# A change to a kernel

A Trainium2 kernel in raw Bass for eight cores. Each change is traced through the code before it is run; then its result is given, and at the end why.

## The kernel

This version passes the check below. Parts that the changes do not touch are left out, as marked.

~~~python
from contextlib import ExitStack
import numpy as np
import concourse.bass as bass
from concourse import mybir
ALU = mybir.AluOpType
ACT = mybir.ActivationFunctionType
AX_X = mybir.AxisListType.X
F32 = mybir.dt.float32
F16 = mybir.dt.float16
I16 = mybir.dt.int16
P = 128
WS = 64.0
MAGIC = 12582912.0
FAR = 1e9
HIGH = ((0, 0), (1, 0))
LOW = ((0, 1),)
PASSES = HIGH + LOW
ITERS = 3
BITS = (32, 16, 8, 4, 2)
ALL_BITS = sum(BITS)
def perceiver_program(nc, d, shapes):
    N, D, M, H, DH, E, F = shapes
    C = D // P
    MT = M // P + 1
    MR = MT - 1
    TAIL = M - MR * P
    EMPTY = (TAIL + 31) // 32 * 32
    G = 3 * D
    GC = G // P
# ... lines 30 to 36 stand in the diff
            return ctx.enter_context(nc.sbuf_tensor(name, shape, dt))
        def sem(name):
            return ctx.enter_context(nc.semaphore(name))
        bank = ctx.enter_context(nc.psum_tensor("bank", [P, 8, 512], F32))
# ... lines 41 to 59 left out
        GU, DN = 2 * F * C, F // P * D
        arena1 = sb("arena1", [P, 2 * (GU + DN)])
        X = arena1[:, 0:MT * C * (P + 1)].rearrange("p (t c n) -> p t c n", t=MT, c=C)
        sizes2 = dict(XT16=MT * P * C, wqk=4 * D, wv=C * D, wihT=C * G, whhT=C * G, A16=C * D, wih16=C * G,
                      whh16=C * G)
# ... lines 65 to 69 left out
        XT16 = at["XT16"].bitcast(F16).rearrange("p (a c m) -> p a c m", a=2, c=C)
# ... lines 71 to 77 left out
        A32 = sb("A32", [P, C, D])
        cols = sb("cols", [P, 2 * C + 2 * GC])
        iw_row = sb("iw_row", [P, D])
# ... lines 81 to 83 left out
        ms = sb("ms", [P, MT])
        ms_eps = sb("ms_eps", [P, MT])
        rinv = sb("rinv", [P, MT])
        h32 = sb("h32", [P, ITERS + 1, C * N])
        h_ws = sb("h_ws", [P, C * N])
        h16 = sb("h16", [P, ITERS + 1, 2, C, N], F16)
# ... lines 90 to 103 stand in the diff
        rz = sb("rz", [P, 2 * C, N])
        cand = sb("cand", [P, C * N])
        new = sb("new", [P, C * N])
        keep = sb("keep", [P, C * N])
        mix = sb("mix", [P, C * N])
        zh = sb("zh", [P, C * N])
        g1 = sb("g1", [P, C * N])
# ... lines 111 to 118 stand in the diff
        kT = sb("kT", [P, KC, N])
        pos_tab = sb("pos_tab", [P, N])
        restart = sb("restart", [P, KC, N])
        one_down = sb("one_down", [P, KC, N + 1])
        gu_early = sb("gu_early", [P, LATE, C, C, 2, FH])
        dn_early = sb("dn_early", [P, LATE, F // P, C, P])
        flat_of = [aqk32[:].rearrange("p w c n -> p (w c n)"), arena1[:], arena1[:, GU + DN:],
                   aqk16[:].bitcast(F32).rearrange("p w a c n -> p (w a c n)")]
# ... lines 127 to 134 left out
        def over(words, dt=F32):
            nonlocal base
            part = arena2[:, base:base + words]
            base += words
            return part if dt == F32 else part.bitcast(dt)
# ... lines 140 to 171 left out
        in_x, in_const, in_wqk, in_cols, in_iw, in_wv, in_wih, in_whh = (
            sem(n) for n in ("in_x", "in_const", "in_wqk", "in_cols", "in_iw", "in_wv", "in_wih", "in_whh"))
        in_X = [sem(f"in_X{k}") for k in range(3)]
        in_aqk, in_av, in_wo, in_pos, in_bo, in_gw = (
            sem(n) for n in ("in_aqk", "in_av", "in_wo", "in_pos", "in_bo", "in_gw"))
        in_ex = [sem(f"in_ex{e}") for e in range(E)]
# ... lines 178 to 186 stand in the diff
            sim_full gate_tanh gate_made pads_made tab_made moved picked up_done down_part cope_added
            logit_done p_exp p_done aT_full aT_done
            o_full y_full x3T_done logits_full e2_in e2_out
            up_full th_done sg_done hid_done hT_full hT_done down_done y_done mask_made step""".split()
# ... lines 191 to 200 stand in the diff
         logit_done, p_exp, p_done, aT_full,
         aT_done, o_full, y_full, x3T_done, logits_full, e2_in, e2_out,
# ... lines 203 to 216 stand in the diff
        QP, KP = ([bank[:, 2 * w + g, 0:HN] for g in range(2)] for w in range(2))
        SIM = [bank[:, 4 + g, 0:HN].rearrange("p (t n) -> p t n", n=N) for g in range(2)]
        EP = [bank[:, 6 + g, 0:HN].rearrange("p (t n) -> p t n", n=N) for g in range(2)]
        VP = bank[:, 0, :]
        AT = [bank[:, 2 + g, 0:2 * P] for g in range(2)]
        O = [[bank[:, b, 0:HN // 2] for b in pair] for pair in ((0, 1), (5, 6))]
        Y = bank[:, 4, 0:P]
        UPS = 3
# ... lines 225 to 234 stand in the diff
               for g, (t0, t1) in enumerate(pairs)]
        block = ctx.enter_context(nc.Block())
# ... lines 237 to 242 stand in the diff
            sp.wait_ge(tail_clear, 1)
            sp.dma_start(X[0:TAIL, MR, :, 0:P], d["ctx_tail"]).then_inc(in_X[2], 16)
            sp.dma_start(at["wv"], d["wv"]).then_inc(in_wv, 16)
            sp.dma_start(at["wihT"], d["wihT"]).then_inc(in_wih, 16)
            sp.dma_start(at["whhT"], d["whhT"]).then_inc(in_whh, 16)
            sp.dma_start(aqk32[:], d["aqk"]).then_inc(in_aqk, 16)
            sp.dma_start(av[:], d["av"]).then_inc(in_av, 16)
            sp.dma_start(pos_tab[:], d["pos"]).then_inc(in_pos, 16)
            for h in range(C):
                sp.dma_start(bo[h * N:(h + 1) * N, :], d["bo"][h].broadcast_to([N, P])).then_inc(in_bo, 16)
            sp.dma_start(gw[:], d["gw"]).then_inc(in_gw, 16)
            sp.dma_start(wo[:], d["wo"]).then_inc(in_wo, 16)
            for e in range(E):
                if e == LATE:
                    sp.wait_ge(aw_lo, 2 * C)
                elif e == LATE + 1:
                    sp.wait_ge(h_ready, ITERS + 1)
                elif e == LATE + 3:
                    sp.wait_ge(k_proj, 2)
                sp.dma_start(gu_of(e), d["gu"][e]).then_inc(in_ex[e], 16)
                sp.dma_start(dn_of(e), d["dn"][e]).then_inc(in_ex[e], 16)
            sp.wait_ge(y_done, 1)
            sp.dma_start(d["out"], y_out[:]).then_inc(stored, 16)
            sp.wait_ge(stored, 16)
        @block.gpsimd
        def _(pool):
# ... lines 269 to 276 stand in the diff
            pool.memset(restart[:], -FAR).then_inc(pool_made, 1)
            pool.wait_ge(pool_made, 4)
            pool.memset(one_down[:, :, 0:1], -FAR).then_inc(pool_made, 1)
# ... lines 280 to 284 left out
            def low_weights(k):
                w, c = divmod(k, C)
                pool.wait_ge(aw_hi, k + 1)
# ... lines 288 to 314 stand in the diff
                        low_weights(k)
            ln_scale(1)
            ln_scale(2)
        @block.scalar
# ... lines 319 to 325 stand in the diff
                act.activation(XT16[:, 0, :, t0 * P:t1 * P], XTP[g], ACT.Copy).then_inc(XT_hi, 1)
            def square_rows(t0, t1):
                for t in range(t0, t1):
                    ins = act.activation(junk[:, t].rearrange("p (c n) -> p c n", c=C), X[:, t, :, 0:P], ACT.Square,
                                         accum_out=ms[:, t:t + 1])
                ins.then_inc(ssq_act, 1)
            for c in range(C):
                act.wait_ge(A_scaled, c + 1)
                act.activation(A16[:, 0, c], A32[:, c], ACT.Copy).then_inc(A_hi, 1)
            def high_hh(c):
                act.wait_ge(in_whh, 16)
                act.activation(whh16[:, 0, c], whhT[:, c], ACT.Copy, scale=WS).then_inc(hh_hi, 1)
            def high_ih(c):
                act.wait_ge(ih_full, c + 1)
                act.wait_ge(iw_scaled, 2)
                act.activation(wih16[:, 0, c, 0:512], FOLD[c][0], ACT.Copy, scale=iw_ws[:, c:c + 1])
                act.activation(wih16[:, 0, c, 512:G], FOLD[c][1], ACT.Copy,
                               scale=iw_ws[:, c:c + 1]).then_inc(ih_hi, 1)
# ... lines 344 to 355 stand in the diff
                act.activation(aqk32[:, w, c], aqk32[:, w, c], ACT.Copy, scale=WS).then_inc(aw_scaled, 1)
                act.wait_ge(aw_scaled, k + 1)
                act.activation(aqk16[:, w, 0, c], aqk32[:, w, c], ACT.Copy).then_inc(aw_hi, 1)
# ... lines 359 to 384 stand in the diff
                    act.wait_ge(shifted, 2 * s + k + 1)
                    act.activation(e32[:, t0:t1], e32[:, t0:t1], ACT.Exp,
                                   scale=float(D) ** -0.5).then_inc(exp_done, 1)
                    if s == 0 and k == 0:
# ... lines 389 to 395 stand in the diff
                    for c in range(1, C):
                        high_ih(c)
                    for c in range(C):
# ... lines 399 to 401 left out
                act.wait_ge(uT_full, s + 1)
                act.activation(u16[:, 0], T, ACT.Copy).then_inc(u_hi, 1)
                act.wait_ge(r_full, s + 1)
                act.activation(rz[:, 0:C], R.rearrange("p (c n) -> p c n", n=N), ACT.Tanh,
                               scale=0.5 / WS).then_inc(r_tanh, 1)
                act.wait_ge(z_full, s + 1)
                act.activation(rz[:, C:2 * C], Z.rearrange("p (c n) -> p c n", n=N), ACT.Tanh,
                               scale=0.5 / WS).then_inc(z_tanh, 1)
                act.wait_ge(n_sum, s + 1)
                act.activation(new[:], cand[:], ACT.Tanh, scale=1.0 / WS).then_inc(n_tanh, 1)
            act.wait_ge(ln_turned, 2)
            act.activation(xT16[:, 0], T, ACT.Copy).then_inc(x_split_hi, 1)
            for g in range(2):
                act.wait_ge(q_proj, g + 1)
                act.activation(qT[:, hv[g]], QP[g].rearrange("p (t n) -> p t n", n=N), ACT.Copy,
                               scale=1.0 / WS).then_inc(q_taken, 1)
            def half_gates(g):
                act.wait_ge(sim_full, g + 1)
                act.activation(gate[:, hv[g]], SIM[g], ACT.Tanh, scale=0.5).then_inc(gate_tanh, 1)
            def both_tables(g):
                act.activation(tab[:, 0, hv[g], 0:N], EP[g], ACT.Copy)
                act.activation(tab[:, 1, hv[g], 0:N], EP[g], ACT.Copy).then_inc(tab_made, 1)
# ... lines 424 to 427 left out
            act.activation(gate[:, hv[1]], gate[:, hv[1]], ACT.Copy, bias=-0.5, scale=0.5).then_inc(gate_made, 1)
            both_tables(1)
            def move(g, i):
                cur, first = i % 2, BITS[i]
                act.wait_ge(picked, 2 * i + g + 1)
                act.activation(tab[:, 1 - cur, hv[g], first:], tab[:, cur, hv[g], first:], ACT.Copy).then_inc(moved, 1)
# ... lines 434 to 436 left out
            act.activation(v32, VP, ACT.Copy).then_inc(v_taken, 1)
# ... lines 438 to 441 left out
            for t in range(HT4):
                ins = act.activation(lg[:, t], SIM[0][:, t], ACT.Exp, bias=hmax[:, t:t + 1], accum_out=hsum[:, t:t + 1])
            ins.then_inc(p_exp, 1)
            act.wait_ge(logit_done, 2)
            act.activation(lg[:, HT4:], lg[:, HT4:], ACT.Exp).then_inc(p_exp, 1)
            def take_turned(g):
                act.wait_ge(aT_full, g + 1)
                act.activation(aT[:, 2 * g:2 * g + 2], AT[g].rearrange("p (u n) -> p u n", u=2), ACT.Copy).then_inc(aT_done, 1)
            def take_heads(g):
                act.wait_ge(o_full, g + 1)
                act.activation(oT[:, 0, 2 * g:2 * g + 2], O[g][0].rearrange("p (u n) -> p u n", n=N),
                               ACT.Copy).then_inc(heads_done[g], 1)
# ... lines 454 to 458 left out
            act.activation(x3T, T, ACT.Copy).then_inc(x3T_done, 1)
            def take_hidden(e):
                act.wait_ge(hT_full, e + 1)
                act.activation(hidT[:, e % 2].rearrange("p c n -> p (c n)"), HT[e % 2], ACT.Copy).then_inc(hT_done, 1)
            for e in range(E):
# ... lines 464 to 466 left out
                act.activation(th[:, e % 2], UP[e % UPS][:, 0:FH], ACT.Tanh, scale=0.5).then_inc(th_done, 1)
                if e == 0:
                    act.wait_ge(e2_in, 1)
                    act.activation(top[:, 3:4], top[:, 2:3], ACT.Exp).then_inc(e2_out, 1)
# ... lines 471 to 475 left out
        def _(pe):
            def split(out, stat, mov, first, last, passes=PASSES):
                todo = [(c, a, b) for a, b in passes for c in range(C)]
                for i, (c, a, b) in enumerate(todo):
                    ins = pe.matmul(out, stat(a, c), mov(b, c), start=(first and i == 0),
                                    stop=(last and i == len(todo) - 1))
                return ins
            def idle(b, n):
                for _ in range(n):
                    pe.matmul(bank[:, b, :], idle16[:, 0:P], idle16[:], start=True, stop=True)
# ... lines 486 to 488 left out
            def ln_turn(n):
                pe.wait_ge(ln_done, n + 1)
                pe.transpose(T, xn[:], ident).then_inc(ln_turned, 1)
            pe.wait_ge(idle_made, 1)
            idle(2, 9)
# ... lines 494 to 496 left out
            for c in range(C):
                for o in range(C):
                    last = pe.matmul(bank[:, c, 0:D], wqk[:, 0, o, c * P:(c + 1) * P], wqk[:, 1, o],
                                     start=(o == 0), stop=(o == C - 1))
                last.then_inc(A_full, 1)
            ln_turn(0)
# ... lines 503 to 509 stand in the diff
                                         start=(o == 0), stop=(o == C - 1))
                last.then_inc(ih_full, 1)
            def query(s, passes, ready):
                pe.wait_ge(ready, s + 1)
                if s == 0:
                    pe.wait_ge(A_lo, C)
                for e in range(C):
                    last = split(Q[:, e * N:(e + 1) * N], lambda a, c: A16[:, a, c, e * P:(e + 1) * P],
                                 lambda b, c: h16[:, s, b, c], passes is HIGH and e == 0,
                                 passes is LOW and e == C - 1, passes)
                if passes is LOW:
# ... lines 521 to 527 stand in the diff
                    for t in range(t0, t1):
                        last = pe.transpose(XTP[g][:, c, (t - t0) * P:(t - t0 + 1) * P], X[:, t, c, 0:P], ident)
                last.then_inc(XT_full, 1)
            def state_squares(s):
                pe.wait_ge(hsq_done, s + 1)
                for c in range(C):
                    last = pe.matmul(HMS, hsq[:, c * N:(c + 1) * N], ones[:, 0:1], start=(c == 0), stop=(c == C - 1))
                last.then_inc(ms_full, 1)
            def spread_scale(s):
# ... lines 537 to 553 stand in the diff
                out, to, b0, wide = GATES[gate]
                if s == 0:
                    pe.wait_ge(ident16_done, 1)
                    pe.wait_ge(b_lo, 1)
                    pe.wait_ge(in_whh, 16)
                    pe.wait_ge(h_ws_done, 1)
                else:
                    pe.wait_ge(hh_lo, C)
                for part in range(2):
                    pe.matmul(out.rearrange("p (c n) -> p c n", n=N), ident16[:],
                              bias16[:, part, b0:b0 + wide].unsqueeze(2).broadcast_to([P, wide, N]),
                              start=(part == 0), stop=False)
                for g in range(C):
# ... lines 567 to 571 left out
                    else:
                        split(to[:, g * N:(g + 1) * N], lambda a, c: whh16[:, a, c, col:col + P],
                              lambda b, c: h16[:, s, b, c], False, False)
            def gates_of_update(s):
                def share(out, g0, passes, last):
                    for g in range(C):
                        col = (g0 + g) * P
                        ins = split(out[:, g * N:(g + 1) * N], lambda a, c: wih16[:, a, c, col:col + P],
                                    lambda b, c: u16[:, b, c * N:(c + 1) * N], False, last and g == C - 1, passes)
                    return ins
                pe.wait_ge(u_hi, s + 1)
                share(R, 0, HIGH, False)
                pe.wait_ge(u_lo, s + 1)
                share(R, 0, LOW, True).then_inc(r_full, 1)
                share(NX, 2 * C, PASSES, True).then_inc(n_full, 1)
                if s == 0:
                    gate_of_state(s, 1)
                share(Z, C, PASSES, True).then_inc(z_full, 1)
            def update(s):
# ... lines 591 to 629 stand in the diff
                    gate_of_state(s, 0)
                else:
                    idle(0, 4)
                pe.wait_ge(upd_done, s + 1)
                pe.transpose(T, upd[:], ident).then_inc(uT_full, 1)
# ... lines 635 to 637 left out
                else:
                    idle(0, 2)
                gates_of_update(s)
                idle(0, 6)
            pe.wait_ge(h_ready, ITERS + 1)
            pe.transpose(T, h32[:, ITERS], ident).then_inc(h_turned, 1)
            idle(0, 4)
            ln_means(1)
            idle(0, 7)
            ln_turn(1)
            idle(0, 3)
            pe.wait_ge(x_split_hi, 1)
            pe.wait_ge(x_split_lo, 1)
            pe.wait_ge(aw_lo, 2 * C)
            def project(w, out, g, done):
                for i, t in enumerate(range(g * HT4, (g + 1) * HT4)):
                    last = split(out[g][:, i * N:(i + 1) * N], lambda a, c: aqk16[:, w, a, c, t * P:(t + 1) * P],
# ... lines 655 to 681 left out
            idle(3, 22)
            pe.wait_ge(picked, 7)
            idle(3, 6)
            def into_scores(g, part, last=False):
# ... lines 686 to 710 left out
            def attend_heads(g):
                pe.wait_ge(aT_done, g + 1)
                for u in range(2):
                    for h in range(2):
                        for r in range(2):
                            rows, out = slice(r * N, (r + 1) * N), slice(h * DH, (h + 1) * DH)
                            first = ((2 * g + u) * 2 + h) * DH
# ... lines 718 to 766 left out
            for c in range(C):
                for h in range(C):
                    last = pe.matmul(bank[h * N:(h + 1) * N, 6, 128:128 + E], x3T[:, c * N:(c + 1) * N], gw[:, c],
# ... lines 770 to 781 left out
        def _(dve):
            steps = [0]
            def link(ins):
                steps[0] += 1
                ins.then_inc(step, 1)
# ... lines 787 to 790 left out
            def ln_apply(n, src):
                dve.wait_ge(ln_sums, n + 1)
                dve.tensor_tensor(ln_md[:, n, 0:1], ln_mv[:, n, 0:1], LN[:, 0:1], ALU.subtract)
# ... lines 794 to 798 left out
                dve.tensor_scalar(xn[:], src, ln_md[:, n, 1:2], ln_r[:, n:n + 1], ALU.subtract,
# ... lines 800 to 805 left out
            dve.wait_ge(in_iw, 16)
            dve.tensor_scalar(iw_row[:], iw_row[:], WS, None, ALU.mult).then_inc(iw_scaled, 1)
            dve.wait_ge(in_cols, 16)
            dve.tensor_scalar(iw_ws[:], cols[:, C:2 * C], WS, None, ALU.mult).then_inc(iw_scaled, 1)
            dve.wait_ge(iw_scaled, 2)
            for c in range(C):
                dve.wait_ge(A_full, c + 1)
                dve.scalar_tensor_tensor(A32[:, c], bank[:, c, 0:D], cols[:, c:c + 1], iw_row[:], ALU.mult,
                                         ALU.mult).then_inc(A_scaled, 1)
            dve.wait_ge(ln_turned, 1)
            dve.tensor_copy(h32[:, 0], T).then_inc(h_ready, 1)
            dve.tensor_scalar(h_ws[:], T, WS, None, ALU.mult).then_inc(h_ws_done, 1)
            dve.tensor_copy(h16[:, 0, 0].rearrange("p c n -> p (c n)"), T).then_inc(h16_hi, 1)
            dve.wait_ge(h_ready, 1)
            dve.wait_ge(h16_hi, 1)
            dve.tensor_tensor(h16[:, 0, 1].rearrange("p c n -> p (c n)"), h32[:, 0],
                              h16[:, 0, 0].rearrange("p c n -> p (c n)"), ALU.subtract).then_inc(h16_lo, 1)
# ... lines 823 to 910 stand in the diff
                dve.tensor_scalar(upd[:], U[:, 0:P], rden[:], None, ALU.mult).then_inc(upd_done, 1)
                dve.wait_ge(u_hi, s + 1)
                dve.tensor_tensor(u16[:, 1], T, u16[:, 0], ALU.subtract).then_inc(u_lo, 1)
            def new_state(s):
# ... lines 915 to 924 left out
                dve.scalar_tensor_tensor(h32[:, s + 1], zh[:], 0.5, mix[:], ALU.mult, ALU.add).then_inc(h_ready, 1)
                if s + 1 < ITERS:
                    flat = "p c n -> p (c n)"
                    dve.scalar_tensor_tensor(h16[:, s + 1, 0].rearrange(flat), zh[:], 0.5, mix[:], ALU.mult,
                                             ALU.add).then_inc(h16_hi, 1)
                    dve.wait_ge(h_ready, s + 2)
                    dve.wait_ge(h16_hi, s + 2)
                    dve.tensor_tensor(h16[:, s + 1, 1].rearrange(flat), h32[:, s + 1],
                                      h16[:, s + 1, 0].rearrange(flat), ALU.subtract).then_inc(h16_lo, 1)
            def biases():
# ... lines 935 to 938 left out
                link(dve.tensor_scalar(bias16[:, 0], bias32[:], WS, None, ALU.mult))
                dve.scalar_tensor_tensor(bias16[:, 1], bias32[:], WS, bias16[:, 0], ALU.mult, ALU.subtract).then_inc(b_lo, 1)
            def low_state_weights(c):
                dve.wait_ge(hh_hi, c + 1)
                dve.scalar_tensor_tensor(whh16[:, 1, c], whhT[:, c], WS, whh16[:, 0, c], ALU.mult,
                                         ALU.subtract).then_inc(hh_lo, 1)
            def low_context(g):
                t0, t1 = pairs[g]
                dve.wait_ge(XT_hi, g + 1)
# ... lines 948 to 979 stand in the diff
                        dve.wait_ge(ih_hi, c + 1)
                        dve.scalar_tensor_tensor(wih16[:, 1, c, 0:512], FOLD[c][0], iw_ws[:, c:c + 1],
                                                 wih16[:, 0, c, 0:512], ALU.mult, ALU.subtract)
                        dve.scalar_tensor_tensor(wih16[:, 1, c, 512:G], FOLD[c][1], iw_ws[:, c:c + 1],
                                                 wih16[:, 0, c, 512:G], ALU.mult, ALU.subtract).then_inc(ih_lo, 1)
                take_update(s)
                if s == 0:
                    low_state_weights(0)
                new_state(s)
            dve.wait_ge(h_turned, 1)
            link(dve.tensor_tensor(x1[:], x_in[:], T, ALU.add))
# ... lines 991 to 995 left out
            dve.tensor_tensor(xT16[:, 1], T, xT16[:, 0], ALU.subtract).then_inc(x_split_lo, 1)
            dve.tensor_copy(xT32, T).then_inc(xT32_done, 1)
            for g in range(2):
                dve.wait_ge(k_proj, g + 1)
                dve.tensor_scalar(kT[:, hv[g]], KP[g].rearrange("p (t n) -> p t n", n=N), DH ** -0.5 / WS, None,
# ... lines 1001 to 1103 left out
            dve.tensor_tensor(lg[:, hv[1]], SIM[1], spread_heads(hmax, 1), ALU.subtract).then_inc(logit_done, 1)
# ... lines 1105 to 1127 left out
            dve.tensor_tensor(top[:, 2:3], top[:, 1:2], top[:, 0:1], ALU.subtract).then_inc(e2_in, 1)
# ... lines 1129 to 1149 left out
def kernel(x, ctx_1024, L0_xattn_Wq, L0_xattn_Wk, L0_xattn_Wv, L0_xattn_gru_wih, L0_xattn_gru_whh, L0_xattn_gru_bih,
# ... lines 1151 to 1154 left out
    B, N, D = x.shape
    M = ctx_1024.shape[1]
    DH = L0_attn_pos_emb.shape[0]
    HD = L0_attn_Wq.shape[1]
    H = HD // DH
    E, F = L0_ffn_gate_up_w.shape[0], L0_ffn_down_w.shape[1]
    C, MR, KC, FH = D // P, M // P, HD // P, F // (D // P)
# ... lines 1162 to 1211 left out
~~~

## The check

Each version is built for the chip and then run in the instruction-level simulator with its race detector on. The run must end, and the outputs must be finite and agree with the reference within bounds. A version can fail by a data race, a semaphore race, a deadlock, NaN or inf, wrong values, a read of memory that it has not written, or a refusal by the build. The simulator fills memory that was never written with NaN and refuses most reads of bytes that still belong to an earlier tile.

## Change 1, to the kernel above

~~~diff
--- before.py
+++ after.py
@@ -30,7 +30,6 @@
     KC = H * DH // P
     TA = 512 // N
     FH = F // C
-    ST = 2
     LATE = 4
     with ExitStack() as ctx:
         def sb(name, shape, dt=F32):
@@ -90,14 +89,13 @@
         hsq = sb("hsq", [P, C * N])
         hms = sb("hms", [P, 1])
         hr = sb("hr", [P, 1])
-        rb = sb("rb", [P, N])
+        q_raw = sb("q_raw", [P, C * N])
+        q32 = sb("q32", [P, C * N])
         q16 = sb("q16", [P, 2, C * N], F16)
-        rr = sb("rr", [P, MT, N])
         e32 = sb("e32", [P, MT, N])
         mx = sb("mx", [P, MT])
         shift = sb("shift", [P, MT])
         sm = sb("sm", [P, MT])
-        rw = sb("rw", [P, MT])
         rden = sb("rden", [P, 1])
         upd = sb("upd", [P, P])
         u16 = sb("u16", [P, 2, C * N], F16)
@@ -111,8 +109,6 @@
         aqk32 = sb("aqk32", [P, 2, C, H * DH])
         aqk16 = sb("aqk16", [P, 2, 2, C, H * DH], F16)
         junk = aqk16[:].rearrange("p w a c n -> p (w a c n)")[:, 0:MT * D].rearrange("p (t n) -> p t n", t=MT)
-        sq = aqk16[:].bitcast(F32).rearrange("p w a c n -> p (w a c n)")[:, MT * D // 2:][:, 0:ST * D].rearrange(
-            "p (t c n) -> p t c n", t=ST, c=C)
         av = sb("av", [P, C, 2, H * DH // 2])
         wo = sb("wo", [P, KC, C, P])
         bo = sb("bo", [P, P])
@@ -178,9 +174,9 @@
         stored = sem("stored")
         names = """pool_made tail_clear ident16_done ln_agg ln_sums ln_var_done ln_r_done ln_done ln_turned
             A_full A_scaled A_hi A_lo ih_full ih_hi ih_lo hh_hi hh_lo b_lo iw_scaled
-            idle_made XT_full XT_hi XT_lo ssq_act sq_done ssq_dve ssq_eps rinv_ready rms_done aw_scaled aw_hi aw_lo
-            h_ready h16_hi h16_lo hsq_done ms_full ms_read hr_ready rb_full rb_ready
-            q_full q_hi q_lo sc_full rr_done rr_late sc_read peaked shifted shift_done exp_done summed inverted weighed
+            idle_made xn_dve xn_pool XT_full XT_hi XT_lo ssq_act ssq_eps rinv_ready aw_scaled aw_hi aw_lo
+            h_ready h16_hi h16_lo hsq_done ms_full ms_read hr_ready rb_full
+            q_full q_out q_done q_hi q_lo sc_full peaked shifted shift_done exp_done summed inverted
             a_done h_ws_done U_full upd_done uT_full u_hi u_lo
             r_full n_full z_full r_tanh z_tanh n_sum n_tanh
             h_turned x1b_done x_split_hi x_split_lo xT32_done q_proj k_proj v_proj q_taken k_taken v_taken
@@ -191,10 +187,10 @@
         S = {n: sem(n) for n in names}
         (pool_made, tail_clear, ident16_done, ln_agg, ln_sums, ln_var_done, ln_r_done, ln_done, ln_turned,
          A_full, A_scaled, A_hi, A_lo, ih_full, ih_hi, ih_lo, hh_hi, hh_lo, b_lo, iw_scaled,
-         idle_made, XT_full, XT_hi, XT_lo, ssq_act, sq_done, ssq_dve, ssq_eps, rinv_ready, rms_done, aw_scaled, aw_hi, aw_lo,
-         h_ready, h16_hi, h16_lo, hsq_done, ms_full, ms_read, hr_ready, rb_full, rb_ready,
-         q_full, q_hi, q_lo, sc_full, rr_done, rr_late, sc_read, peaked, shifted, shift_done, exp_done, summed, inverted,
-         weighed, a_done, h_ws_done, U_full, upd_done, uT_full, u_hi, u_lo,
+         idle_made, xn_dve, xn_pool, XT_full, XT_hi, XT_lo, ssq_act, ssq_eps, rinv_ready, aw_scaled, aw_hi, aw_lo,
+         h_ready, h16_hi, h16_lo, hsq_done, ms_full, ms_read, hr_ready, rb_full,
+         q_full, q_out, q_done, q_hi, q_lo, sc_full, peaked, shifted, shift_done, exp_done, summed, inverted,
+         a_done, h_ws_done, U_full, upd_done, uT_full, u_hi, u_lo,
          r_full, n_full, z_full, r_tanh, z_tanh, n_sum, n_tanh,
          h_turned, x1b_done, x_split_hi, x_split_lo, xT32_done, q_proj, k_proj, v_proj, q_taken, k_taken,
          v_taken, sim_full, gate_tanh, gate_made, pads_made, tab_made, moved, picked, up_done, down_part, cope_added,
@@ -203,14 +199,13 @@
          up_full, th_done, sg_done, hid_done, hT_full, hT_done, down_done, y_done, mask_made, step) = (S[n] for n in names)
         heads_done = [sem(f"heads_done{g}") for g in range(2)]
         half_step = [sem(f"half_step{g}") for g in range(2)]
-        SC = bank[:, 0:2, :].rearrange("p b n -> p (b n)")[:, 0:MT * N].rearrange("p (t n) -> p t n", n=N)
         U = bank[:, 2, 0:P + 1]
         R, Z = bank[:, 3, 0:C * N], bank[:, 5, 0:C * N]
         NX, NH = bank[:, 4, 0:C * N], bank[:, 4, C * N:2 * C * N]
-        T, Q = bank[:, 6, 0:P], bank[:, 6, P:P + C * N]
-        FOLD = ((bank[:, 6, :], bank[:, 7, 512 - (G - 512):]), (bank[:, 4, :], bank[:, 5, 0:G - 512]))
+        T, Q = bank[:, 6, 0:P], bank[:, 2, 256:256 + C * N]
+        FOLD = ((bank[:, 6, :], bank[:, 0, 512 - (G - 512):]), (bank[:, 4, :], bank[:, 5, 0:G - 512]))
         LN = bank[:, 7, 0:2]
-        HMS, RB = bank[0:N, 7, 8:9], bank[:, 7, 64:64 + N]
+        HMS, RB = bank[0:N, 6, 256:257], bank[:, 6, 320:320 + N]
         HT4 = KC // 2
         HN = HT4 * N
         hv = [slice(g * HT4, (g + 1) * HT4) for g in range(2)]
@@ -225,10 +220,8 @@
         UP = [bank[:, k, :] for k in range(UPS)]
         HT = [bank[:, 3 + k, 0:C * P] for k in range(2)]
         OUT = bank[:, 5, 0:P]
-        SPREAD_AT = 4
-        halves = ((0, TA), (TA, MT))
         parts = ((0, TA // 2), (TA // 2, TA), (TA, MT))
-        EARLY = 3
+        SC = [bank[:, b, 0:(t1 - t0) * N].rearrange("p (t n) -> p t n", n=N) for b, (t0, t1) in zip((0, 1, 7), parts)]
         pairs = [(t0, min(t0 + 2, MT)) for t0 in range(0, MT, 2)]
         loads = ((0, TA // 2), (TA // 2, TA), (TA, MR))
         XTP = [bank[:, 3 + g % 3, 0:C * (t1 - t0) * P].rearrange("p (c n) -> p c n", c=C)
@@ -237,6 +230,7 @@
         @block.sync
         def _(sp):
             sp.dma_start(x_in[:], d["x"]).then_inc(in_x, 16)
+            sp.dma_start(iw_row[:], d["iw_row"].broadcast_to([P, D])).then_inc(in_iw, 16)
             sp.dma_start(const[:], d["const"]).then_inc(in_const, 16)
             for k, (t0, t1) in enumerate(loads):
                 sp.dma_start(X[:, t0:t1, :, 0:P], d["ctx_main"][:, t0:t1]).then_inc(in_X[k], 16)
@@ -269,8 +263,11 @@
             pool.memset(idle16[:], 0.0).then_inc(idle_made, 1)
             pool.memset(X[:, MR], 0.0).then_inc(tail_clear, 1)
             pool.wait_ge(tail_clear, 1)
-            pool.memset(X[EMPTY:EMPTY + 1, MR, :, P:P + 1], 1e-6 * N * 1e-6 ** 0.5).then_inc(tail_clear, 1)
+            pool.memset(X[EMPTY:EMPTY + 1, MR, :, P:P + 1], 1e-6 * N).then_inc(tail_clear, 1)
             pool.wait_ge(tail_clear, 2)
+            pool.memset(X[0:TAIL, MR, :, P:P + 1], 1.0).then_inc(tail_clear, 1)
+            pool.wait_ge(tail_clear, 3)
+            pool.memset(X[:, 0:MR, :, P:P + 1], 1.0).then_inc(tail_clear, 1)
             pool.memset(minus_half[:], -0.5).then_inc(pool_made, 1)
             pool.memset(ones[:], 1.0).then_inc(pool_made, 1)
             pool.memset(one_down[:], -1.0).then_inc(pool_made, 1)
@@ -288,27 +285,26 @@
                 pool.tensor_tensor(aqk16[:, w, 1, c], aqk32[:, w, c], aqk16[:, w, 0, c],
                                    ALU.subtract).then_inc(aw_lo, 1)
             def row_norms(k):
-                t0, t1 = halves[k]
+                t0, t1 = parts[k]
                 pool.wait_ge(ssq_eps, k + 1)
                 pool.tensor_tensor(rinv[:, t0:t1], ms_eps[:, t0:t1], minus_half[:, t0:t1], ALU.pow).then_inc(rinv_ready, 1)
             ln_scale(0)
             for c in range(C):
                 pool.wait_ge(A_hi, c + 1)
                 pool.tensor_tensor(A16[:, 1, c], A32[:, c], A16[:, 0, c], ALU.subtract).then_inc(A_lo, 1)
-            pool.wait_ge(in_X[2], 32)
-            for t in range(MT - ST, MT):
-                pool.tensor_tensor(sq[:, t - MT + ST], X[:, t, :, 0:P], X[:, t, :, 0:P], ALU.mult).then_inc(sq_done, 1)
+            def normal_pair(k):
+                t0 = parts[k][0] + 2
+                pool.wait_ge(rinv_ready, k + 1)
+                pool.tensor_tensor(X[:, t0:t0 + 2, :, 0:P], X[:, t0:t0 + 2, :, 0:P],
+                                   rinv[:, t0:t0 + 2].unsqueeze(2).unsqueeze(3).broadcast_to([P, 2, C, P]),
+                                   ALU.mult).then_inc(xn_pool, 1)
             for s in range(ITERS):
                 pool.wait_ge(ms_read, s + 1)
                 pool.tensor_tensor(hr[0:N], hms[0:N], minus_half[0:N, 0:1], ALU.pow).then_inc(hr_ready, 1)
                 if s == 0:
-                    row_norms(0)
-                    row_norms(1)
-                t0, t1 = parts[2]
-                pool.wait_ge(rinv_ready, 2)
-                pool.wait_ge(rb_ready, s + 1)
-                pool.tensor_tensor(rr[:, t0:t1], rinv[:, t0:t1].unsqueeze(2).broadcast_to([P, t1 - t0, N]),
-                                   rb[:].unsqueeze(1).broadcast_to([P, t1 - t0, N]), ALU.mult).then_inc(rr_late, 1)
+                    for k in range(3):
+                        row_norms(k)
+                        normal_pair(k)
                 if s:
                     pool.wait_ge(a_done, 3 * s + 3)
                     for k in range((s - 1) * C, s * C):
@@ -319,7 +315,6 @@
         def _(act):
             act.dma_start(cols[:], d["cols"]).then_inc(in_cols, 16)
             act.dma_start(at["wqk"], d["wqk"]).then_inc(in_wqk, 16)
-            act.dma_start(iw_row[:], d["iw_row"].broadcast_to([P, D])).then_inc(in_iw, 16)
             def high_context(g):
                 t0, t1 = pairs[g]
                 act.wait_ge(XT_full, g + 1)
@@ -344,12 +339,9 @@
             def square_state(s):
                 act.wait_ge(h_ready, s + 1)
                 act.activation(hsq[:], h32[:, s], ACT.Square, scale=float(D) ** -0.5).then_inc(hsq_done, 1)
-            def high_query(s):
+            def take_query(s):
                 act.wait_ge(q_full, s + 1)
-                act.activation(q16[:, 0], Q, ACT.Copy, scale=1.0 / WS).then_inc(q_hi, 1)
-            def take_rb(s):
-                act.wait_ge(rb_full, s + 1)
-                act.activation(rb[:], RB, ACT.Copy).then_inc(rb_ready, 1)
+                act.activation(q_raw[:], Q, ACT.Copy, scale=1.0 / WS).then_inc(q_out, 1)
             def scale_weights(k):
                 w, c = divmod(k, C)
                 act.wait_ge(in_aqk, 16)
@@ -359,26 +351,19 @@
             for s in range(ITERS):
                 square_state(s)
                 if s == 0:
-                    act.wait_ge(in_X[0], 16)
+                    for k in range(2):
+                        act.wait_ge(in_X[k], 16)
+                        square_rows(*parts[k])
+                        if k == 0:
+                            take_query(s)
                     high_context(0)
-                    square_rows(0, 2)
                     high_context(1)
-                    square_rows(2, TA // 2)
-                    high_context(2)
-                high_query(s)
-                if s == 0:
-                    act.wait_ge(in_X[1], 16)
-                    square_rows(TA // 2, TA // 2 + 2)
-                    high_context(EARLY)
-                    square_rows(TA // 2 + 2, TA)
-                take_rb(s)
-                if s == 0:
                     act.wait_ge(in_X[2], 32)
-                    for g in range(EARLY + 1, len(pairs)):
+                    square_rows(*parts[2])
+                    for g in range(2, len(pairs)):
                         high_context(g)
-                        t = TA + g - EARLY - 1
-                        square_rows(t, t + 1)
                 else:
+                    take_query(s)
                     scale_weights((s - 1) * C)
                 for k in range(2):
                     t0, t1 = parts[k]
@@ -389,7 +374,7 @@
                         high_ih(0)
                 act.wait_ge(shift_done, s + 1)
                 for t in range(*parts[2]):
-                    ins = act.activation(e32[:, t], e32[:, t], ACT.Exp, scale=float(D) ** -0.5,
+                    ins = act.activation(e32[:, t], SC[2][:, t - TA], ACT.Exp, scale=float(D) ** -0.5,
                                          bias=shift[:, t:t + 1], accum_out=sm[:, t:t + 1])
                 ins.then_inc(exp_done, 1)
                 if s == 0:
@@ -503,7 +488,7 @@
             def fold_values(e):
                 pe.wait_ge(in_wv, 16)
                 pe.wait_ge(in_wih, 16)
-                pe.wait_ge(rb_ready, 1)
+                pe.wait_ge(shifted, 1)
                 for out, g0, g1 in ((FOLD[e][0], 0, 512), (FOLD[e][1], 512, G)):
                     for o in range(C):
                         last = pe.matmul(out, wv[:, o, e * P:(e + 1) * P], wihT[:, o, g0:g1],
@@ -521,7 +506,7 @@
                     last.then_inc(q_full, 1)
             def turn_context(g):
                 t0, t1 = pairs[g]
-                pe.wait_ge(in_X[min(t0 // (TA // 2), 2)], 16 if t0 < TA else 32)
+                pe.wait_ge((xn_dve, xn_pool)[g % 2 if g < 6 else 0], (1, 1, 2, 2, 3, 3, 4)[g])
                 if g > 2:
                     pe.wait_ge(XT_lo, g - 2)
                 for c in range(C):
@@ -537,17 +522,15 @@
                 pe.wait_ge(hr_ready, s + 1)
                 pe.matmul(RB, hr[0:N].broadcast_to([N, P]), ident[0:N, 0:N], start=True, stop=True).then_inc(rb_full, 1)
             def scores(s, k):
-                t0, t1 = halves[k]
-                if s == 0:
-                    pe.wait_ge(XT_lo, (TA // 2, len(pairs))[k])
+                t0, t1 = parts[k]
+                if s == 0:
+                    pe.wait_ge(XT_lo, (2, 4, len(pairs))[k])
                 for passes, ready in ((HIGH, q_hi), (LOW, q_lo)):
                     pe.wait_ge(ready, s + 1)
                     for t in range(t0, t1):
-                        last = split(SC[:, t], lambda a, c: XT16[:, a, c, t * P:(t + 1) * P],
+                        last = split(SC[k][:, t - t0], lambda a, c: XT16[:, a, c, t * P:(t + 1) * P],
                                      lambda b, c: q16[:, b, c * N:(c + 1) * N], passes is HIGH and t == t0,
                                      passes is LOW and t == t1 - 1, passes)
-                        if s and k == 0 and passes is HIGH and t == SPREAD_AT:
-                            spread_scale(s)
                 last.then_inc(sc_full, 1)
             GATES = ((R, R, 0, C), (Z, Z, C, C), (bank[:, 4, 0:2 * C * N], NH, 2 * C, 2 * C))
             def gate_of_state(s, gate):
@@ -591,39 +574,36 @@
                 for k, (t0, t1) in enumerate(parts):
                     pe.wait_ge(a_done, 3 * s + k + 1)
                     if s == 0 and k == 0:
-                        pe.wait_ge(rms_done, 1)
-                        pe.wait_ge(tail_clear, 2)
+                        pe.wait_ge(tail_clear, 4)
                     for t in range(t0, t1):
                         for c in range(C):
                             last = pe.matmul(U[c * N:(c + 1) * N], e32[:, t], X[:, t, c], start=(t == 0),
                                              stop=(t == MT - 1))
                 last.then_inc(U_full, 1)
             for s in range(ITERS):
-                if s == 0:
-                    for g in range(EARLY):
+                state_squares(s)
+                query(s, HIGH, h16_hi)
+                query(s, LOW, h16_lo)
+                if s:
+                    idle(0, 2)
+                spread_scale(s)
+                if s == 0:
+                    idle(1, 4)
+                    for g in range(4):
                         turn_context(g)
-                if s:
-                    state_squares(s)
-                query(s, HIGH, h16_hi)
-                if s == 0:
-                    state_squares(s)
-                query(s, LOW, h16_lo)
-                if s == 0:
-                    for g in range(EARLY, len(pairs) - 1):
+                    scores(s, 0)
+                    scores(s, 1)
+                    for g in range(4, len(pairs)):
                         turn_context(g)
-                        idle(2, 1)
-                    spread_scale(s)
-                scores(s, 0)
-                if s == 0:
-                    turn_context(len(pairs) - 1)
                     fold_values(0)
-                scores(s, 1)
-                if s == 0:
+                    scores(s, 2)
                     fold_values(1)
                 else:
+                    for k in range(3):
+                        scores(s, k)
                     for gate in range(3):
                         gate_of_state(s, gate)
-                    pe.wait_ge(sc_read, 3 * s + 3)
+                    pe.wait_ge(shifted, 2 * s + 1)
                     idle(0, 8)
                 update(s)
                 if s == 0:
@@ -823,88 +803,62 @@
             def state_scale_start(s):
                 dve.wait_ge(ms_full, s + 1)
                 dve.tensor_scalar(hms[0:N], HMS, 1e-6, None, ALU.add).then_inc(ms_read, 1)
-            def low_query(s):
+            def scale_query(s):
+                dve.wait_ge(q_out, s + 1)
+                dve.wait_ge(rb_full, s + 1)
+                dve.tensor_tensor(q32[:].rearrange("p (c n) -> p c n", c=C), q_raw[:].rearrange("p (c n) -> p c n", c=C),
+                                  RB.unsqueeze(1).broadcast_to([P, C, N]), ALU.mult).then_inc(q_done, 1)
+                dve.wait_ge(q_done, s + 1)
+                dve.tensor_copy(q16[:, 0], q32[:]).then_inc(q_hi, 1)
                 dve.wait_ge(q_hi, s + 1)
-                dve.scalar_tensor_tensor(q16[:, 1], Q, 1.0 / WS, q16[:, 0], ALU.mult, ALU.subtract).then_inc(q_lo, 1)
+                dve.tensor_tensor(q16[:, 1], q32[:], q16[:, 0], ALU.subtract).then_inc(q_lo, 1)
             def bc(t):
                 return t.unsqueeze(2).broadcast_to([P, t.shape[1], N])
-            def row_rms():
-                for c in range(C):
-                    dve.tensor_tensor(X[:, 0:MR, c, P], ms_eps[:, 0:MR], rinv[:, 0:MR], ALU.mult)
-                    ins = dve.tensor_tensor(X[0:TAIL, MR, c, P:P + 1], ms_eps[0:TAIL, MR:MT], rinv[0:TAIL, MR:MT],
-                                            ALU.mult)
-                ins.then_inc(rms_done, 1)
-            def both_norms(s):
-                dve.wait_ge(rb_ready, s + 1)
-                if s == 0:
-                    dve.wait_ge(rinv_ready, 1)
-                dve.tensor_tensor(rr[:, 0:TA], bc(rinv[:, 0:TA]), rb[:].unsqueeze(1).broadcast_to([P, TA, N]),
-                                  ALU.mult).then_inc(rr_done, 1)
+            def normal_rows(tiles):
+                for t in tiles:
+                    ins = dve.tensor_scalar(X[:, t, :, 0:P], X[:, t, :, 0:P], rinv[:, t:t + 1], None, ALU.mult)
+                ins.then_inc(xn_dve, 1)
+            def peak(s, n):
+                t0, t1 = parts[n]
+                dve.wait_ge(sc_full, 3 * s + n + 1)
+                dve.reduce_max(mx[:, t0:t1], SC[n], AX_X).then_inc(peaked, 1)
+            def shift_down(s, n):
+                t0, t1 = parts[n]
+                dve.wait_ge(peaked, 3 * s + n + 1)
+                dve.tensor_tensor(e32[:, t0:t1], SC[n], bc(mx[:, t0:t1]), ALU.subtract).then_inc(shifted, 1)
             def softmax(s):
-                first, middle, last = parts
-                def read(part):
-                    t0, t1 = part
-                    dve.tensor_tensor(e32[:, t0:t1], SC[:, t0:t1], rr[:, t0:t1], ALU.mult).then_inc(sc_read, 1)
-                def peak(n, part):
-                    t0, t1 = part
-                    dve.wait_ge(sc_read, 3 * s + n + 1)
-                    dve.reduce_max(mx[:, t0:t1], e32[:, t0:t1], AX_X).then_inc(peaked, 1)
-                def shift_down(n, part):
-                    t0, t1 = part
-                    dve.wait_ge(peaked, 3 * s + n + 1)
-                    dve.tensor_tensor(e32[:, t0:t1], e32[:, t0:t1], bc(mx[:, t0:t1]), ALU.subtract).then_inc(shifted, 1)
-                def total(n, part):
-                    t0, t1 = part
+                def total(n):
+                    t0, t1 = parts[n]
                     dve.wait_ge(exp_done, 3 * s + n + 1)
                     dve.reduce_sum(sm[:, t0:t1], e32[:, t0:t1], AX_X).then_inc(summed, 1)
-                def invert(n, part):
-                    t0, t1 = part
+                def invert(n):
+                    t0, t1 = parts[n]
                     if n < 2:
                         dve.wait_ge(summed, 2 * s + n + 1)
+                    else:
+                        dve.wait_ge(exp_done, 3 * s + 3)
                     dve.reciprocal(sm[:, t0:t1], sm[:, t0:t1]).then_inc(inverted, 1)
-                def weigh(n, part):
-                    t0, t1 = part
+                def attend(n):
+                    t0, t1 = parts[n]
                     dve.wait_ge(inverted, 3 * s + n + 1)
-                    dve.tensor_tensor(rw[:, t0:t1], sm[:, t0:t1], rinv[:, t0:t1], ALU.mult).then_inc(weighed, 1)
-                def attend(n, part):
-                    t0, t1 = part
-                    dve.wait_ge(weighed, 3 * s + n + 1)
-                    dve.tensor_tensor(e32[:, t0:t1], e32[:, t0:t1], bc(rw[:, t0:t1]), ALU.mult).then_inc(a_done, 1)
+                    dve.tensor_tensor(e32[:, t0:t1], e32[:, t0:t1], bc(sm[:, t0:t1]), ALU.mult).then_inc(a_done, 1)
                 if s:
-                    both_norms(s)
-                dve.wait_ge(rr_done, s + 1)
-                dve.wait_ge(sc_full, 2 * s + 1)
-                read(first)
-                read(middle)
-                peak(0, first)
-                peak(1, middle)
-                shift_down(0, first)
-                if s == 0:
-                    dve.wait_ge(ssq_eps, 2)
-                    dve.wait_ge(rinv_ready, 2)
-                    row_rms()
+                    peak(s, 0)
+                    shift_down(s, 0)
+                else:
                     biases()
-                dve.wait_ge(sc_full, 2 * s + 2)
-                dve.wait_ge(rr_late, s + 1)
-                read(last)
-                total(0, first)
-                shift_down(1, middle)
-                invert(0, first)
-                peak(2, last)
-                weigh(0, first)
-                u0, u1 = last
+                peak(s, 1)
+                shift_down(s, 1)
+                peak(s, 2)
+                u0, u1 = parts[2]
                 dve.wait_ge(peaked, 3 * s + 3)
                 dve.tensor_scalar(shift[:, u0:u1], mx[:, u0:u1], -float(D) ** -0.5, None,
                                   ALU.mult).then_inc(shift_done, 1)
-                attend(0, first)
-                total(1, middle)
-                invert(1, middle)
-                weigh(1, middle)
-                attend(1, middle)
-                dve.wait_ge(exp_done, 3 * s + 3)
-                invert(2, last)
-                weigh(2, last)
-                attend(2, last)
+                for n in range(3):
+                    if n < 2:
+                        total(n)
+                    invert(n)
+                    attend(n)
             def take_update(s):
                 dve.wait_ge(U_full, s + 1)
                 link(dve.reciprocal(rden[:], U[:, P:P + 1]))
@@ -948,32 +902,36 @@
                 dve.tensor_tensor(XT16[:, 1, :, t0 * P:t1 * P], XTP[g], XT16[:, 0, :, t0 * P:t1 * P],
                                   ALU.subtract).then_inc(XT_lo, 1)
             def row_scale(k):
-                t0, t1 = halves[k]
-                dve.wait_ge(ssq_act, (4, 7)[k])
-                if k == 1:
-                    dve.wait_ge(ssq_dve, 1)
+                t0, t1 = parts[k]
+                dve.wait_ge(ssq_act, k + 1)
                 dve.tensor_scalar(ms_eps[:, t0:t1], ms[:, t0:t1], 1.0 / D, 1e-6, ALU.mult, ALU.add).then_inc(ssq_eps, 1)
             for s in range(ITERS):
-                if s == 0:
+                state_scale_start(s)
+                if s == 0:
+                    row_scale(0)
+                    dve.wait_ge(rinv_ready, 1)
+                    normal_rows((0, 1))
+                    scale_query(s)
+                    row_scale(1)
                     low_context(0)
-                state_scale_start(s)
-                if s == 0:
-                    for g in range(1, EARLY):
+                    dve.wait_ge(rinv_ready, 2)
+                    normal_rows((4, 5))
+                    low_context(1)
+                    row_scale(2)
+                    low_context(2)
+                    dve.wait_ge(rinv_ready, 3)
+                    normal_rows((8, 9))
+                    normal_rows((12,))
+                    low_context(3)
+                    peak(s, 0)
+                    shift_down(s, 0)
+                    for g in range(4, len(pairs)):
                         low_context(g)
-                low_query(s)
-                if s == 0:
-                    low_context(EARLY)
-                    dve.wait_ge(sq_done, ST)
-                    dve.reduce_sum(ms[:, MT - ST:MT], sq[:, 0:ST].rearrange("p t c n -> p t (c n)"),
-                                   AX_X).then_inc(ssq_dve, 1)
-                    row_scale(0)
-                    for g in range(EARLY + 1, len(pairs)):
-                        low_context(g)
-                    row_scale(1)
-                    both_norms(s)
-                elif s == 1:
-                    for c in range(1, C):
-                        low_state_weights(c)
+                else:
+                    if s == 1:
+                        for c in range(1, C):
+                            low_state_weights(c)
+                    scale_query(s)
                 softmax(s)
                 if s == 0:
                     for c in range(C):
~~~

### Trace

1. The hunks, in order:
- `ST`, `rb`, `rr`, `rw` and `sq` go. `q_raw` and `q32` are added (512 bytes per partition each, while larger buffers are dropped).
- Semaphores: `xn_dve`, `xn_pool`, `q_out`, `q_done` come in; `sq_done`, `ssq_dve`, `rms_done`, `rb_ready`, `rr_*`, `sc_read`, `weighed` go.
- PSUM: `Q` moves to bank 2, columns 256 up; `FOLD[0][1]` to bank 0; `HMS` and `RB` to bank 6; `SC` becomes three pieces in banks 0, 1, 7.
- The `iw_row` load moves to sync.
- Pool: denominator column memsets (`tail_clear` to 4), `row_norms` by parts, `normal_pair`.
- ACT: `take_query`, squares by part, exp of part 2 straight from `SC[2]`.
- PE: new waits in `fold_values` and `turn_context`, three score parts, `state_squares` first in every iteration, `spread_scale` after the query.
- DVE: `scale_query`, `normal_rows`, new softmax and new order.

2. Shapes. `normal_rows((12,))` and the seven-entry tuple give MT=13. T holds P columns and equals C*N; FOLD with G-512 fits C=2, N=64, D=256, G=768. Then TA=8 and parts are (0,4), (4,8), (8,13). The SC pieces take 256, 256 and 320 columns, each inside its bank of 512.

3. Does `turn_context` wait for the right normaliser? g=0: tiles 0,1, `xn_dve` 1. g=1: tiles 2,3, `xn_pool` 1. g=2: 4,5, `xn_dve` 2. g=3: 6,7, `xn_pool` 2. g=4: 8,9, `xn_dve` 3. g=5: 10,11, `xn_pool` 3. g=6: tile 12, `xn_dve` 4. The DVE calls are (0,1), (4,5), (8,9), (12,), and the pool takes t0+2 and t0+3. All match. Each in-place write is behind `rinv_ready`, then `ssq_eps`, then `ssq_act` k+1, so ACT's square read and the load are finished.

4. Can iteration 0 lock up? DVE needs `ms_full` 1 (PE after `hsq_done`), then `ssq_act` 1 (ACT), then `rinv_ready` 1 (pool after `ms_read` 1). `scale_query` needs `q_out` (ACT after the first squares) and `rb_full` (PE after `hr_ready`). `low_context(0)` needs ACT's `high_context(0)`, which follows only the squares of part 1 and PE's turn 0. Turn 3 needs `xn_pool` 2, whose `row_scale(1)` precedes `low_context(0)`, and `XT_lo` 1. `row_scale(2)` needs `ssq_act` 3, which ACT reaches after `high_context(1)`. `scores(0,0)` needs `XT_lo` 2, `scores(0,1)` needs 4, and DVE does `low_context(3)` before `peak(s, 0)`. `fold_values` needs `shifted` 1, given before turn 6 matters. No cycle.

5. Softmax counts. `sc_full` rises three per iteration and `peak` waits 3s+n+1. `shifted` rises two, and ACT waits 2s+k+1. The last part waits `shift_done` s+1 and `exp_done` 3s+3. For s=1, n=2 the values of `sc_full` and `exp_done` are 6 and 6. They match.

6. Does fold into bank 0 meet a reader of `SC[0]`? `pe.wait_ge(shifted, 1)` sits behind both DVE reads of `SC[0]` and behind the RB read in `scale_query`. FOLD[1] in banks 4 and 5 follows `scores(0, 2)`, which waits `XT_lo` 7. Closed.

7. Do Q and U in bank 2 clear each other's bits? Q's group finishes in the LOW pass before `q_full`. U starts only after `a_done`, which depends on `q_done`. The next query waits for `h16_hi` of the new state, after DVE has read U. U's two starts lie on partitions 0-63 and 64-127, which are different quadrants. Closed.

8. Bank 7: LN is read before the first state exists. `SC[2]` is read by DVE's peak, then by ACT after `shift_done`, with `exp_done` before `a_done`; later writers sit behind that. Idle matmuls in bank 0 for s>0 wait for `shifted` 2s+1. Closed.

9. Bank 6 now holds T (columns 0-127), HMS (256) and RB (320-383). Who reads T when PE writes HMS in iteration 0? DVE issues three reads of T: `dve.tensor_copy(h32[:, 0], T).then_inc(h_ready, 1)`, then `dve.tensor_scalar(h_ws[:], T, ...).then_inc(h_ws_done, 1)`, then `dve.tensor_copy(h16[:, 0, 0]..., T).then_inc(h16_hi, 1)`. ACT's `square_state(0)` waits only `h_ready` 1, reached after the first read, and raises `hsq_done` to 1.

10. PE after `ln_turn(0)` goes directly to `state_squares(0)`: `pe.wait_ge(hsq_done, s + 1)`, then the matmul into HMS. The wait on `h16_hi` stands in `query`, now after it; `h_ws_done` is waited for in `gate_of_state`, later still. ACT's chain from `h_ready` covers neither the second nor the third DVE read, since neither had to finish for `h_ready` to reach 1.

11. Could anything else order them? PE's earlier waits precede the transpose into T itself. HMS is on partitions 0-63 of bank 6 and the T reads on partitions 0-127 of the same bank, so two quadrants are shared. The Trainium skill's PSUM page says a TensorE write and a VectorE read in one bank and quadrant collide even on disjoint columns, with no arbitration. By time: two DVE reads of 128 fp32 from PSUM take roughly 250 ns each, while the ACT square takes roughly 300 ns, so the HMS write falls near the third read. In the old code HMS lay in bank 7 and the s=0 squares came after the query's `h16_hi` wait; the two changes together open the gap.

12. Later iterations: the new state comes from `zh` and `mix`, not T, and the last T read precedes it. RB's write waits `hr_ready`, behind DVE's HMS read. Only iteration 0 is exposed.

13. Weighing: shapes, counts, idle banks, folds and the normalised tiles close. The remaining fault is PE's HMS matmul in bank 6 against DVE's second and third reads of T, which no semaphore orders. The forecast is a PSUM bank conflict reported as a data race before outputs are compared.

Verdict before the run: it fails with a data race (chance of passing: 13 in 100).

### Result

The version failed with a data race.

~~~text
PsumBankConflict: PSUM bank conflict (core 0): PE WRITE(bank) and the earlier DVE READ(bank) both use PSUM bank 6, partitions 0-31, and nothing orders them: the earlier instruction is DVE instruction #15 and engine PE is only synchronized with DVE instructions through #13.
Prior Instruction I-1591 : DVE TensorCopy out=[dt.float16@h16_set:[[1024, 128], [1, 128]]] in=[dt.float32@bank_set+3072:[[4096, 128], [1, 128]]]  update:S[h16_hi]++1
Current Instruction I-393 :  PE Matmult wait:S[hsq_done]>=1 out=[dt.float32@bank_set+3328:[[4096, 64], [1, 1]]] in=[dt.float32@ones_set:[[128, 128], [1, 1]], dt.float32@hsq_set:[[128, 128], [1, 64]]] start_tensor_calc=True stop_tensor_calc=False tile_size=(128, 64) tile_position=(0, 0) 
~~~

## Trying a fix

Steps 9 to 11 found it: I-393 is the HMS matmul at +3328, I-1591 (DVE #15) the h16_hi copy out of T at +3072, and hsq_done covers DVE only through #13. Waiting for h16_hi in state_squares covers both later T reads.

~~~diff
--- before.py
+++ after.py
@@ -515,4 +515,5 @@
                 last.then_inc(XT_full, 1)
             def state_squares(s):
+                pe.wait_ge(h16_hi, s + 1)
                 pe.wait_ge(hsq_done, s + 1)
                 for c in range(C):
~~~

The third T read raises h16_hi, and DVE finishes its instructions in order, so the HMS write follows all three. In each iteration DVE reaches that increment before it waits for ms_full, and query waits for the same count next, so no cycle arises. The moved banks 0, 2 and 7 recount as ordered at the printed lines; a fault in another reused buffer, hidden by this early stop, is the main risk. Chance of passing: 82 in 100.

The patched version passed the check.

The pass confirms that waiting for `h16_hi` before the HMS matmul orders it after all three T reads; the patched version was not run on a chip. The patch cures the fault and keeps the new banks and PE's new order. For s>0 the wait is more order than needed: it gives up the overlap of `state_squares` with DVE's `h16_hi` instruction. By the printed lines the same wait under `if s == 0` would be enough; that version was not run.

## Why change 1 failed

The rule is in the message and in the Trainium skill's PSUM page: two engines may not touch one bank and quadrant unordered, even at disjoint columns. Before the change `HMS` had bank 7, apart from `T`, and the first `state_squares` followed a query that had waited for `h16_hi`; either was enough. On a chip an overlap raises `PSUM_COLLISION` and can corrupt the read; whether the timing overlaps was not run.

The trace in hindsight. The forecast was right: steps 9, 10 and 11 decided it, and they hold. Step 2's values of N, D and G were inferred, since the shapes are left out; the message's 128-wide T and 64-partition output fit them. Step 8 is too broad: the `idle(0, 8)` before `update` waits for `shifted` 2s+1, and the later idles of the iteration stand behind that wait. The `idle(0, 2)` after the query runs earlier, and the query's wait for `h16_hi`, which DVE raises after its reads of `SC[0]` in the iteration before, is enough to order it. The pass of the patched version settles the remaining suspicions for the simulator: the Q and U sharing of bank 2, the fold into bank 0 and the tile normalising all ran clean.

To carry over. When a PSUM region moves into a bank that another region uses, or its accesses are reordered, list every access by other engines to the same bank and quadrants, reads included. Check that each is ordered before or after each access to the moved region; a wait for the instruction that feeds it data need not cover the others.
